# A change to a kernel

A Trainium2 kernel in raw Bass. Each change is traced through the code before it is run; then its result is given, and at the end why.

## The inputs

From the reference program:

~~~python
kernel_name = 'mk_conv_preact_d2_conv_nchw128_4916a9'
~~~

The reference program's inputs, by name, type and shape:

~~~text
x: float32 [8, 128, 256, 256]
L0_conv_w_c1: float32 [128, 512]
L0_conv_b_c1: float32 [128]
L0_conv_bn1_g: float32 [128]
L0_conv_bn1_b: float32 [128]
L0_conv_dw_w: float32 [128, 1, 3, 3]
L0_conv_dw_b: float32 [128]
L0_conv_gn_g: float32 [128]
L0_conv_gn_b: float32 [128]
L0_conv_pw1_w: float32 [128, 128]
L0_conv_pw1_b: float32 [128]
L0_conv_pw2_w: float32 [128, 128]
L0_conv_pw2_b: float32 [128]
L0_conv_w_c2: float32 [512, 128]
L0_conv_b_c2: float32 [512]
L0_conv_bn2_g: float32 [512]
L0_conv_bn2_b: float32 [512]
L1_conv_kernel: float32 [4, 4]
~~~

## The kernel

This version passes the check below. Parts that the changes do not touch are left out, as marked.

~~~python
import numpy as np
import concourse.bass as bass
from concourse import mybir
from contextlib import ExitStack
F32 = mybir.dt.float32
F32R = mybir.dt.float32r
BF16 = mybir.dt.bfloat16
ALU = mybir.AluOpType
ACT = mybir.ActivationFunctionType
AX = mybir.AxisListType
B, C, H, W = 8, 128, 256, 256
HW = H * W
# ... lines 13 to 17 left out
BANK = 512
TAPS = 9
BN_W = 6
V_BC1, V_BN1G, V_BN1B, V_DWB, V_GNG, V_GNB, V_PW1B, V_PW2B = range(8)
V_BC2, V_BN2G, V_BN2B, V_DWW = 8, 12, 16, 20
V_ALL = V_DWW + TAPS
# ... lines 24 to 30 left out
K_QM = K_M48 + 48
# ... lines 32 to 52 left out
class Chain:
    def __init__(self, engine, semaphore, base=0):
        self.engine, self.semaphore, self.base, self.n = engine, semaphore, base, 0
    def link(self, instruction):
        self.n += 1
        instruction.then_inc(self.semaphore, 1)
        self.engine.wait_ge(self.semaphore, self.base + self.n)
def build(nc, x, vec, wc1, pw1, pw2, wc2, kern, halo_k, const, out):
# ... lines 61 to 63 left out
    with ExitStack() as keep:
        def sbk(name, shape, dt=F32):
            return keep.enter_context(nc.sbuf_tensor(name, shape, dt))
        V = sbk("vectors", [128, V_ALL])
# ... lines 68 to 74 left out
        keepers = dict(sem=sem, V=V, KR=KR, neg_half=neg_half,
                       x_gmean=x_gmean, x_cmean=x_cmean, z_sum=z_sum, z_sq=z_sq)
        phase_conv1(nc, keepers, x, vec, wc1, kern, halo_k, const, z_d)
        K = sbk("constants", [128, K_ALL])
        n128 = sbk("mean_over_channels", [128, 128])
        quarter = sbk("quarter", [128, 128])
        gram = sbk("gram", [128, C + 1])
        keepers.update(K=K, n128=n128, quarter=quarter, gram=gram)
# ... lines 83 to 94 left out
STR = 4
AGAIN = CH1 - RES
ZP = 6
# ... lines 98 to 114 left out
STREAM = [item for item in numbered(LOAD_ORDER) if item[0] != "a"]
# ... lines 116 to 118 left out
def phase_conv1(nc, kp, x, vec, wc1, kern, halo_k, const, z_d):
    V = kp["V"]
    CW = ROWS1 * W
    ZW = CW // 4
    with ExitStack() as ctx:
        sb = lambda name, shape, dt=F32: ctx.enter_context(nc.sbuf_tensor(name, shape, dt))
        ps = lambda name, shape: ctx.enter_context(nc.psum_tensor(name, shape, F32))
# ... lines 126 to 141 left out
        bias = sb("z_bias", [128, 1])
        zp = [ps(f"z_psum{i}", [128, ZW]) for i in range(ZP)]
        small = ps("small1", [128, 4])
# ... lines 145 to 165 left out
        def wait_loaded(engine, b, kind, i, last):
            if kind == "a":
                engine.wait_ge(s_home[i], b * 16 + 16)
                return
            if last:
                at = i
                engine.wait_ge(s_flow[at % STR], (FILLS0 + (B - 1) * FILLS + at // STR + 1) * 16)
            else:
                at = STREAM_AT[(kind, i)]
                batch = b if kind == "r" else b - 1
                engine.wait_ge(s_flow[at % STR], batch * (FILLS * 16) + (FILLS0 + at // STR + 1) * 16)
        @block.sync
        def _(sp):
            for dst, src in ((g4[:], const[:, K_G4:K_G4 + C]), (V[:], vec), (w_sub, wc1), (kp["KR"][:], kern)):
                sp.dma_start(dst, src).then_inc(s_const, 16)
            def fetch(b, kind, i, slot):
                dst, done = (home[:, i, :], s_home[i]) if kind == "a" else (flow[:, slot, :], s_flow[slot])
# ... lines 183 to 194 left out
            def body(b, first):
                nxt = b + 1
                now = nxt - 1
                for kind, i in numbered(LOAD_ORDER):
                    into, less = (now, 0) if kind == "r" else (nxt, 1)
# ... lines 200 to 204 left out
                    if at >= STR:
                        before = STREAM[at - STR]
                        wait_taken(into, less - (before[0] == "s"), *before)
                    elif first:
                        wait_taken(into, less, *flowing[at - STR])
                    else:
                        before = STREAM[at - STR]
                        wait_taken(into, less + (before[0] != "s"), *before)
# ... lines 213 to 216 left out
            for i in range(AGAIN):
                if i >= STR:
                    wait_taken(B - 1, 0, "r", i - STR)
                else:
                    before = STREAM[i - STR]
                    wait_taken(B - 1, before[0] != "s", *before)
# ... lines 223 to 231 left out
        def _(dve):
            dve.wait_ge(s_const, 16 * 4)
            pair = w_sub.rearrange("p (a b) o -> p a b o", b=2)
            nc.vector.tensor_tensor(t_ab[:, 0:2, :], pair[:, :, 0, :], pair[:, :, 1, :], ALU.add).then_inc(s_prep, 1)
# ... lines 236 to 239 left out
            nc.vector.tensor_tensor(wp[:, :, 0, :], tp[:, :, 0, :], tp[:, :, 1, :], ALU.add).then_inc(s_prep, 1)
# ... lines 241 to 244 left out
            def count(b, q, prologue):
# ... lines 246 to 252 left out
                for k in range(CW // BANK):
                    piece = (home if kind == "a" else flow)[:, at, k * BANK:(k + 1) * BANK]
                    ins = nc.vector.bn_stats(stats[:, q * (CW // BANK) + k, :], piece)
                ins.then_inc(s_stat, 1)
            def fold(b):
# ... lines 258 to 266 left out
                ch.link(nc.vector.scalar_tensor_tensor(d[:], d[:], d[:], mv[:, 1:2], ALU.mult, ALU.add))
# ... lines 268 to 270 left out
                nc.vector.tensor_scalar(ve[:], small[:, 1:2], EPS, None, ALU.add).then_inc(s_ve, 1)
# ... lines 272 to 275 left out
                nc.vector.tensor_scalar(bias[:], small[:, 2:3], -1.0, None, ALU.mult).then_inc(s_bias, 1)
                assert ch.n == LINKS1
            for q in range(CH1):
                count(0, q, True)
            with dve.Fori(0, B - 1) as b:
                fold(b)
                for q in range(CH1):
                    count(b + 1, q, False)
            fold(B - 1)
        @block.tensor
        def _(pe):
            pe.wait_ge(s_const, 16 * 4)
            def body(b, last):
# ... lines 289 to 293 left out
                for p in range(4):
                    ins = nc.tensor.matmul(small[:, 2:3], w_f[:, p, :], negb[:], start=(p == 0), stop=(p == 3))
                ins.then_inc(s_bmm, 1)
                for q, (kind, i) in enumerate(CONVS):
# ... lines 298 to 302 left out
                    for half in range(ZW // BANK):
                        rows = slice(half * 4, half * 4 + 4)
                        for p in range(4):
                            ins = nc.tensor.matmul(zp[q % ZP][:, half * BANK:(half + 1) * BANK],
                                                   w_f[:, p, :], px[:, p // 2, p % 2, rows, :],
                                                   start=(p == 0), stop=(p == 3))
                    ins.then_inc(s_conv, 1)
# ... lines 310 to 313 left out
        def _(act):
# ... lines 315 to 317 left out
            with act.Fori(0, B) as b:
                act.wait_ge(s_bias, b + 1)
                for q, (kind, i) in enumerate(CONVS):
                    act.wait_ge(s_conv, b * CH1 + q + 1)
                    act.wait_ge(s_zst[q % ZT], b * 16 * (CH1 // ZT) + 16 * (q // ZT + 1))
                    nc.scalar.activation(zt[:, q % ZT, :], zp[q % ZP][:], ACT.Identity, bias=bias[:],
                                         accum_out=kp["z_sum"][:, bass.ds(b * CH1 + q, 1)]).then_inc(s_evac, 1)
                    act.wait_ge(s_evac, b * CH1 + q + 1)
                    nc.scalar.activation(zp[q % ZP][:], zp[q % ZP][:], ACT.Square, bias=bias[:],
                                         accum_out=kp["z_sq"][:, bass.ds(b * CH1 + q, 1)]).then_inc(s_sq, 1)
                    chunk = chunk_of(kind, i)
                    act.dma_start(zv[bass.ds(b, 1), :, chunk * ZW:(chunk + 1) * ZW].rearrange("b c n -> c (b n)"),
                                  zt[:, q % ZT, :]).then_inc(s_zst[q % ZT], 16)
            for i in range(ZT):
                act.wait_ge(s_zst[i], 16 + 16 * B * CH1 // ZT)
R2 = 8
UNIT2 = R2 * W2
HALF = BANK
STEPS = H2 // R2
ALL2 = B * STEPS
# ... lines 338 to 344 stand in the diff
LAG_TAPS = 2
LAG_STATS = 3
# ... lines 347 to 357 stand in the diff
for unit in range(ALL2):
    DVE_BEFORE.append(DVE_BEFORE[-1] + split_of(unit)[1])
    ACT_BEFORE.append(ACT_BEFORE[-1] + split_of(unit)[2])
    ADD_BEFORE.append(ADD_BEFORE[-1] + split_of(unit)[2] - 1)
PRODUCTS = [(e, n) for e in range(ALL2) for n in range(split_of(e)[2])]
def phase_mix(nc, kp, pw1, pw2, const, z_d, u_d):
    K, V, n128, neg_half = kp["K"], kp["V"], kp["n128"], kp["neg_half"]
    gram = kp["gram"]
    with ExitStack() as ctx:
        sb = lambda name, shape, dt=F32: ctx.enter_context(nc.sbuf_tensor(name, shape, dt))
        ps = lambda name, shape: ctx.enter_context(nc.psum_tensor(name, shape, F32))
        sem = kp["sem"]
        ring = sb("h_ring", [128, R2 * RING + 2, W2 + 2])
        o_buf = sb("depthwise_out", [128, O_SLOTS, UNIT2])
        z_in = sb("z_in", [128, LOADED, UNIT2])
        h_in = sb("h_in", [128, LOADED, UNIT2])
        diag = sb("tap_diagonals", [128, PE_MOST, C])
# ... lines 375 to 381 stand in the diff
        bst = sb("o_stats", [128, HALVES, BN_W])
        mv = sb("o_mean_var", [128, 2])
        waiter = sb("waiter2", [128, 1])
        t = sb("small_columns", [128, 10])
# ... lines 386 to 394 stand in the diff
        s_id = sem("identity_loaded")
        s_zero = sem("ring_edges_zeroed")
        s_fill = sem("gap_rows_zeroed")
        s_lk = sem("vector_link2")
        s_lk_tap = sem("tap_link")
        s_lk_ln = sem("layer_norm_link")
        s_pow = sem("pow_wanted2")
        s_rs = sem("rstd_ready2")
        s_bn1 = sem("bn1_ready")
        s_z = [sem(f"z_loaded{i}") for i in range(LOADED)]
        s_h = sem("h_rows_ready")
        s_hst = [sem(f"h_stored{i}") for i in range(8)]
        s_hin = [sem(f"h_loaded{i}") for i in range(LOADED)]
        s_dw = sem("dw_psum_ready")
        s_pr = sem("tap_products_ready")
        s_add = sem("tap_products_added")
        s_oo = sem("depthwise_complete")
        s_o = sem("o_stats_done")
        s_lnm = sem("ln_columns_ready")
        s_lna = sem("ln_average_ready")
        s_ln = sem("pw1_folded_ready")
        s_lnb = sem("pw1_bias_product")
        s_b1 = sem("pw1_bias_ready")
        s_p1 = sem("pw1_ready")
        s_g1 = sem("gelu1_ready")
        s_p2 = sem("pw2_ready")
        s_u = sem("u_ready")
        s_tr = sem("u_transposed_psum")
        s_ut = sem("u_transposed_sbuf")
        s_gm = sem("gram_half_done")
        s_gacc = sem("gram_added")
        s_ust = [sem(f"u_stored{i}") for i in range(LOADED)]
        zv = z_d.rearrange("c b n -> b c n")
        uv = u_d.rearrange("c b n -> b c n")
        block = ctx.enter_context(nc.Block())
        def place_of(e):
            return e // STEPS * (STEPS + 1) + e % STEPS
        def last_reader(at):
            b, j = divmod(at, STEPS + 1)
            return b * STEPS + min(j + 1, STEPS - 1) if j < STEPS else min((b + 1) * STEPS, ALL2 - 1)
        def wait_place(engine, at):
            if at < RING:
                return
            engine.wait_ge(s_oo, last_reader(at - RING) + 1)
            b, j = divmod(at - RING, STEPS + 1)
            if j < STEPS:
                e = b * STEPS + j
                engine.wait_ge(s_hst[e % 8], 16 * (e // 8 + 1))
        def tap(k, e, first=0, rows=R2):
            kh, kw = k // 3, k % 3
            r = place_of(e) % RING * R2 + kh + first
            return ring[:, r:r + rows, kw:kw + W2]
        def rows_of(e):
            r = 1 + place_of(e) % RING * R2
            return ring[:, r:r + R2, 1:1 + W2]
        def wait_rows(engine, e):
            if e % STEPS == STEPS - 1:
                engine.wait_ge(s_h, e + 1)
# ... lines 453 to 460 stand in the diff
        def _(sp):
            sp.dma_start(K[:, 0:C], const[:, 0:C]).then_inc(s_id, 16)
            def part(d, e):
                b, j = divmod(e, STEPS)
                return d[b, :, j * UNIT2:(j + 1) * UNIT2]
            def load_z(e):
                if e >= LOADED:
                    sp.wait_ge(s_h, e - LOADED + 1)
                sp.dma_start(z_in[:, e % LOADED, :], part(zv, e)).then_inc(s_z[e % LOADED], 16)
            def store_h(e):
                sp.wait_ge(s_h, e + 1)
# ... lines 472 to 482 stand in the diff
            sp.dma_start(w1[:], pw1).then_inc(s_w, 16)
            sp.dma_start(w2[:], pw2).then_inc(s_w, 16)
            sp.dma_start(K[:, C:], const[:, C:]).then_inc(s_w, 16)
            for p in range(ALL2 + LEAVE + 1):
                l = p - LEAVE
                if p + 2 < ALL2:
                    load_z(p + 2)
                if 0 <= p - 1 < ALL2:
                    store_h(p - 1)
                if 0 <= l + 2 < ALL2:
                    load_h(l + 2)
                if 0 <= l - 1:
                    store_u(l - 1)
            sp.wait_ge(s_w, 48)
            for i in range(LOADED):
                sp.wait_ge(s_ust[i], 16 * len(range(i, ALL2, LOADED)))
        @block.gpsimd
        def _(pool):
            pool.memset(ring[:, 0:1, :], 0.0).then_inc(s_zero, 1)
            pool.memset(ring[:, 1:R2 * RING + 2, 0:W2 + 2:W2 + 1], 0.0).then_inc(s_zero, 1)
            pool.memset(u_tr[:, :, :, C:C + 1], 1.0).then_inc(s_zero, 1)
            pool.memset(n128[:], 1.0 / C).then_inc(s_zero, 1)
            pool.memset(kp["quarter"][:], 1.0 / GRP).then_inc(s_zero, 1)
            def gap(b):
                at = b * (STEPS + 1) + STEPS
                wait_place(pool, at)
                r = 1 + at % RING * R2
                if at % RING == 0:
                    pool.memset(ring[:, R2 * RING + 1, :], 0.0)
                if at % RING == RING - 1:
                    pool.memset(ring[:, 0, :], 0.0)
                pool.memset(ring[:, r:r + R2:R2 - 1, :], 0.0).then_inc(s_fill, 1)
            def power(n):
                pool.wait_ge(s_pow, n)
                nc.gpsimd.tensor_tensor(t[:, 3:4], t[:, 2:3], neg_half[:, 0:1], ALU.pow).then_inc(s_rs, 1)
            def sum_products(e, n):
                first = products[:, ACT_BEFORE[e] % PR_SLOTS, :]
                pool.wait_ge(s_pr, ACT_BEFORE[e] + n + 1)
                if n > 1:
                    pool.wait_ge(s_add, ADD_BEFORE[e] + n - 1)
                nc.gpsimd.tensor_tensor(first, first, products[:, (ACT_BEFORE[e] + n) % PR_SLOTS, :],
                                        ALU.add).then_inc(s_add, 1)
            power(1)
            for e in range(ALL2):
# ... lines 527 to 536 stand in the diff
                nc.gpsimd.tensor_tensor(o, o, products[:, ACT_BEFORE[e] % PR_SLOTS, :], ALU.add).then_inc(s_oo, 1)
            power(B + 1)
        @block.vector
        def _(dve):
            N = float(B * HW2)
            lk = Chain(dve, s_lk)
            lk.link(nc.vector.memset(gram[:], 0.0))
            lk.link(nc.vector.reduce_sum(t[:, 0:1], kp["z_sum"][:], AX.X))
            lk.link(nc.vector.reduce_sum(t[:, 1:2], kp["z_sq"][:], AX.X))
            lk.link(nc.vector.tensor_scalar(t[:, 0:2], t[:, 0:2], 1.0 / N, None, ALU.mult))
            lk.link(nc.vector.tensor_tensor(t[:, 4:5], t[:, 0:1], t[:, 0:1], ALU.mult))
            lk.link(nc.vector.tensor_tensor(t[:, 4:5], t[:, 1:2], t[:, 4:5], ALU.subtract))
            nc.vector.tensor_scalar(t[:, 2:3], t[:, 4:5], EPS, None, ALU.add).then_inc(s_pow, 1)
            lk.link(nc.vector.tensor_tensor(t[:, 5:6], t[:, 0:1], V[:, V_BC1:V_BC1 + 1], ALU.add))
            lk.link(nc.vector.tensor_tensor(t[:, 6:7], V[:, V_BC1:V_BC1 + 1], t[:, 5:6], ALU.subtract))
            dve.wait_ge(s_rs, 1)
            lk.link(nc.vector.tensor_tensor(bn1_a[:], t[:, 3:4], V[:, V_BN1G:V_BN1G + 1], ALU.mult))
            nc.vector.scalar_tensor_tensor(bn1_d[:], t[:, 6:7], bn1_a[:], V[:, V_BN1B:V_BN1B + 1],
                                           ALU.mult, ALU.add).then_inc(s_bn1, 1)
            dve.wait_ge(s_id, 16)
            for k in range(PE_MOST):
# ... lines 558 to 588 stand in the diff
                nc.vector.memset(waiter[:], 0.0)
                ln.link(nc.vector.bn_aggr(mv[:], bst[:].rearrange("p a b -> p (a b)")))
                ln.link(nc.vector.tensor_tensor(t[:, 0:1], mv[:, 0:1], V[:, V_DWB:V_DWB + 1], ALU.add))
                nc.vector.scalar_tensor_tensor(t[:, 1:2], t[:, 0:1], t[:, 0:1], mv[:, 1:2],
# ... lines 593 to 600 stand in the diff
            def norm_fold(b):
                if b == 0:
                    dve.wait_ge(s_w, 48)
                dve.wait_ge(s_rs, b + 2)
                ln.link(nc.vector.tensor_tensor(t[:, 6:7], t[:, 3:4], V[:, V_GNG:V_GNG + 1], ALU.mult))
                ln.link(nc.vector.tensor_scalar(w1f[:, b % 2, :], w1[:], t[:, 6:7], None, ALU.mult))
                nc.vector.scalar_tensor_tensor(t[:, 7:8], t[:, 8:9], t[:, 6:7], V[:, V_GNB:V_GNB + 1],
                                               ALU.mult, ALU.add).then_inc(s_ln, 1)
            def norm_bias(b):
                dve.wait_ge(s_lnb, b + 1)
                nc.vector.tensor_tensor(b1[:, b % 2:b % 2 + 1], tr_p[:, 0:1], V[:, V_PW1B:V_PW1B + 1],
                                        ALU.add).then_inc(s_b1, 1)
            def add_gram(b):
                dve.wait_ge(s_gm, (b + 1) * HALVES)
# ... lines 615 to 692 stand in the diff
                    pe.wait_ge(s_gacc, m // HALVES)
                for q in range(4):
                    ins = nc.tensor.matmul(g_p[:, 0:C + 1], u_tr[:, m % 2, q, 0:C], u_tr[:, m % 2, q, :],
# ... lines 696 to 728 stand in the diff
            act.wait_ge(s_zero, 2)
            def gelu_first(e):
                act.wait_ge(s_z[e % LOADED], 16 * (e // LOADED + 1))
                at = place_of(e)
                wait_place(act, at)
                rows = by_rows(z_in[:, e % LOADED, :])
                if at % RING == RING - 1:
                    nc.scalar.activation(ring[:, 0, 1:1 + W2], rows[:, R2 - 1, :], ACT.Gelu,
                                         scale=bn1_a[:], bias=bn1_d[:])
                if at % RING == 0 and at > 0:
# ... lines 739 to 754 stand in the diff
                nc.scalar.activation(u_tr[:, m % 2, :, 0:C], tr_p[:].rearrange("p (q c) -> p q c", c=C),
                                     ACT.Copy).then_inc(s_ut, 1)
            def tap_product(e, n):
                if n == 0:
                    wait_rows(act, e)
                i = ACT_BEFORE[e] + n
                if i >= PR_SLOTS:
                    e0, n0 = PRODUCTS[i - PR_SLOTS]
                    if n0 == 0:
                        act.wait_ge(s_oo, e0 + 1)
                    else:
                        act.wait_ge(s_add, ADD_BEFORE[e0] + n0)
                k = TAPS - split_of(e)[2] + n
# ... lines 768 to 789 stand in the diff
XW = ROWS3 * W
XS = 4
US = 4
YS = 8
KS = 4
AHEAD3 = 2
LAG_SPLIT = 3
LAG_BLUR = 4
LAG_LOAD = AHEAD3 + 1
LAG_STORE = AHEAD3 + LAG_BLUR + 1
LAG_SEAM = LAG_STORE + 2
PADW = W + 4
QUAD = 4
NQ = NG // QUAD
LINKS_GN = 7
FIRST, SECOND, MIDDLE, DRAIN, END = range(5)
def group_at(b, phase, k, lag):
# ... lines 807 to 809 left out
def phase_tail(nc, kp, wc2, x, u_d, y_d, out):
    K, V, neg_half, gram, quarter = kp["K"], kp["V"], kp["neg_half"], kp["gram"], kp["quarter"]
# ... lines 812 to 814 left out
    with ExitStack() as ctx:
        sb = lambda name, shape, dt=F32: ctx.enter_context(nc.sbuf_tensor(name, shape, dt))
        ps = lambda name, shape: ctx.enter_context(nc.psum_tensor(name, shape, F32))
# ... lines 818 to 826 left out
        u_t = sb("u_in", [128, US, UW])
# ... lines 828 to 854 left out
        cv = [ps(f"conv2_psum{s}", [128, BANK]) for s in range(4)]
        bl = [ps(f"blur_psum{t}", [128, GRP, W]) for t in range(2)]
        small = cv[2]
        s_w = sem("conv2_weights_loaded")
# ... lines 859 to 866 left out
        s_u = [sem(f"u_in_loaded{i}") for i in range(US)]
# ... lines 868 to 902 left out
        def phases(engine, body):
            body(0, FIRST)
            body(1, SECOND)
            with engine.Fori(2, B) as b:
# ... lines 907 to 910 left out
        def _(sp):
            sp.dma_start(w[:], wc2).then_inc(s_w, 16)
            def load_unit(b, k):
                sp.wait_ge(s_sq, b * UNITS + k + 1)
                sp.dma_start(u_t[:, k % US, :],
                             uv[bass.ds(b, 1), :, k * UW:(k + 1) * UW].rearrange("b c n -> c (b n)")
                             ).then_inc(s_u[k % US], 16)
# ... lines 918 to 921 left out
            def load_group(b, k):
# ... lines 923 to 928 left out
                slot = g % YS
                sp.wait_ge(s_st[slot], b * (32 * NG // YS) - 32 * NG // YS + 32 * (g // YS) + 32)
                for t in range(2):
                    sp.dma_start(y_t[:, slot, t], yr[bass.ds(n * GRP, GRP), t * 128:(t + 1) * 128, :].rearrange(
                        "c p w -> p c w")).then_inc(s_in[slot], 16)
# ... lines 934 to 970 left out
        def _(pool):
            for y in (y_hi, y_lo):
                for cols in (slice(0, 2), slice(2 + W, PADW)):
                    pool.memset(y[:, :, :, cols].bitcast(F32), 0.0).then_inc(s_set, 1)
            for y in (seam_hi, seam_lo):
                for cols in (slice(0, 2), slice(2 + W, PADW)):
# ... lines 977 to 979 left out
            def rests(b, phase, k):
# ... lines 981 to 987 left out
                for t in range(2):
                    part = slice(t * GRP, (t + 1) * GRP)
# ... lines 990 to 1005 left out
        def _(dve):
# ... lines 1007 to 1022 left out
            b2 = V[:, V_BC2:V_BC2 + 4]
            lk.link(nc.vector.tensor_tensor(t4[:, 0, :], cv[3][:, 0:4], b2, ALU.add))
            nc.vector.tensor_scalar(t4[:, 1, :], cv[3][:, 4:8], EPS, None, ALU.add).then_inc(s_v, 1)
            lk.link(nc.vector.tensor_tensor(t4[:, 3, :], b2, t4[:, 0, :], ALU.subtract))
            for kw in range(4):
                for kh in range(4):
                    for to, first, cols in ((band, K_TM, 128), (sband, K_SM, 48)):
# ... lines 1030 to 1034 left out
                        else:
                            lk.link(nc.vector.scalar_tensor_tensor(to[:, kw, :], mask, scalar, to[:, kw, :],
                                                                   ALU.mult, ALU.add))
# ... lines 1038 to 1041 left out
            nc.vector.tensor_scalar(d_t[:, 4 * C:8 * C], band_lo[:].bitcast(F32).rearrange("p k m -> p (k m)"), 0.0, None,
                                    ALU.not_equal, ALU.add, accum_out=rest_n[:]).then_inc(s_v, 1)
            dve.wait_ge(s_rs, 1)
            lk.link(nc.vector.tensor_tensor(bn2_a[:], t4[:, 2, :], V[:, V_BN2G:V_BN2G + 4], ALU.mult))
            lk.link(nc.vector.tensor_tensor(t4[:, 4, :], t4[:, 3, :], bn2_a[:], ALU.mult))
            nc.vector.tensor_tensor(bn2_d[:], t4[:, 4, :], V[:, V_BN2B:V_BN2B + 4], ALU.add).then_inc(s_bn2, 1)
            dve.wait_ge(s_p, 5)
            nc.vector.tensor_copy(rest_i[:], cv[0][0:1, 0:1]).then_inc(s_ready, 1)
            def pairs(b, k):
                for p in range(2):
                    dve.wait_ge(s_ge, b * (4 * UNITS) + 4 * k + 2 * p + 2 + 4)
                    for m, op in enumerate((ALU.add, ALU.subtract)):
                        ins = nc.vector.tensor_tensor(sums_t[:, 2 * m + p, :], g_t[:, k % 2, p, :], cv[2 * p + 1][:], op)
                    ins.then_inc(s_s1, 1)
            def quads(b, k):
# ... lines 1057 to 1059 left out
                for e, op in enumerate((ALU.add, ALU.subtract)):
                    ins = nc.vector.tensor_tensor(dv[:, :, e], sv[:, :, 0], sv[:, :, 1], op)
                ins.then_inc(s_s2, 1)
            def residual(b, k):
                i = k % XS
                dve.wait_ge(s_x[i], b * (16 * UNITS // XS) + 16 * (k // XS) + 16)
                dve.wait_ge(s_s2, b * UNITS + k + 1)
                nc.vector.scalar_tensor_tensor(x_t[:, i, :], d_t[:], 0.5, x_t[:, i, :],
                                               ALU.mult, ALU.add).then_inc(s_y, 1)
            def take(b, k, t):
# ... lines 1070 to 1072 left out
                nc.vector.scalar_tensor_tensor(y_t[:, g % YS, t], bl[t][:], rs_b[:, bass.ds(n, 1)],
                                               y_t[:, g % YS, t], ALU.mult, ALU.add).then_inc(s_ev, 1)
            def take_seam(b, k):
# ... lines 1076 to 1079 left out
                nc.vector.scalar_tensor_tensor(keep_t[:, q % KS, :], small[0:48, 0:W], rs_s[:, bass.ds(at, 1)],
                                               keep_t[:, q % KS, :], ALU.mult, ALU.add).then_inc(s_sev, 1)
            def body(b, phase):
# ... lines 1083 to 1085 left out
                for k in range(LAG_BLUR if phase == END else UNITS):
                    if phase <= MIDDLE:
                        pairs(b, k)
                    if done and k == 1:
# ... lines 1090 to 1094 left out
                        gl.link(nc.vector.scalar_tensor_tensor(st[:, 2:3], st[:, 0:1], 2.0 / NCH, st[:, 1:2],
                                                               ALU.mult, ALU.add))
# ... lines 1097 to 1099 left out
                    if done and k == 2:
                        dve.wait_ge(s_grs, b)
                        dve.wait_ge(s_gl, b * LINKS_GN)
                        for j, col in enumerate((9, 8)):
                            nc.vector.tensor_scalar(spread[:, j, :], K[:, K_GM:K_GM + NG], st[:, col:col + 1],
                                                    None, ALU.mult)
                            ins = nc.vector.tensor_scalar(spread_s[:, j, :], K[:, K_QM:K_QM + NQ], st[:, col:col + 1],
                                                          None, ALU.mult)
                        ins.then_inc(s_gsp, 1)
                    if phase <= MIDDLE:
                        quads(b, k)
                        residual(b, k)
                    if done and k == 1:
# ... lines 1113 to 1115 left out
                        nc.vector.scalar_tensor_tensor(st[:, 7:8], small[:, 1:2], EPS, st[:, 6:7],
                                                       ALU.add, ALU.subtract).then_inc(s_gve, 1)
# ... lines 1118 to 1135 left out
        def _(pe):
            pe.wait_ge(s_w, 16)
# ... lines 1138 to 1144 left out
            for s in range(4):
                nc.tensor.matmul(cv[3][:, s:s + 1], w[:, s * C:(s + 1) * C], mean_u[:], start=True, stop=True)
                ins = nc.tensor.matmul(cv[3][:, 4 + s:5 + s], prod[:, s * C:(s + 1) * C], ones[:], start=True, stop=True)
            ins.then_inc(s_p, 1)
# ... lines 1149 to 1154 left out
            def convolve(b, phase, k):
                pe.wait_ge(s_u[k % US], b * (16 * UNITS // US) + 16 * (k // US) + 16)
                for s in range(4):
# ... lines 1158 to 1168 left out
                    nc.tensor.matmul(cv[s][:], w[:, s * C:(s + 1) * C], u_t[:, k % US, :],
                                     start=True, stop=True).then_inc(s_mm, 1)
            def blur(b, k, t, products):
# ... lines 1172 to 1177 left out
                for m, (wt, y) in enumerate(products):
                    if m == 1:
                        pe.wait_ge(s_lo, 2 * at + t + 1)
                    for kw in range(4):
                        for c in range(2):
                            ch = t * GRP + 2 * c
                            ins = nc.tensor.matmul(bl[t][:, 2 * c:2 * c + 2, :], wt[:, kw, :],
# ... lines 1185 to 1187 left out
                ins.then_inc(s_t, 1)
            def seam(b, phase, k, products):
# ... lines 1190 to 1199 left out
                for m, (wt, y) in enumerate(products):
                    for kw in range(4):
                        ins = nc.tensor.matmul(small[0:48, 0:W], wt[:, kw, :], y[:, kw:kw + W],
                                               start=(m == 0 and kw == 0),
                                               stop=(m == len(products) - 1 and kw == 3))
                ins.then_inc(s_smm, 1)
# ... lines 1206 to 1247 left out
        def _(act):
# ... lines 1249 to 1258 left out
            def gelus(b, k):
                act.wait_ge(s_s1, b * (2 * UNITS) + 2 * k + 2)
                for s in range(4):
# ... lines 1262 to 1264 left out
                    nc.scalar.activation(to, cv[s][:], ACT.Gelu, scale=bn2_a[:, s:s + 1],
                                         bias=bn2_d[:, s:s + 1], **more).then_inc(s_ge, 1)
            def finish(b, k):
# ... lines 1268 to 1272 left out
                nc.scalar.activation(junk[:], x_t[:, i, :], ACT.Square, bias=neg_gm[:, bass.ds(b, 1)],
                                     accum_out=y_sq[:, bass.ds(b, 1), k]).then_inc(s_sq, 1)
            def split(b, phase, k):
# ... lines 1276 to 1278 left out
                slot = g % YS
                act.wait_ge(s_in[slot], b * (32 * NG // YS) - 32 * NG // YS + 32 * (g // YS) + 32)
# ... lines 1281 to 1286 left out
                src = y_t[:, slot].rearrange("p t c w -> p (t c) w")
                nc.scalar.activation(y_hi[:, h, :, 2:2 + W], src, ACT.Identity,
                                     bias=nm_b[:, bass.ds(n, 1)]).then_inc(s_hi, 1)
                nc.scalar.activation(y_c[:], src, ACT.Identity,
                                     bias=nm_b[:, bass.ds(n, 1)]).then_inc(s_c, 1)
            def split_seam(b, phase, k):
# ... lines 1293 to 1297 left out
                nc.scalar.activation(seam_hi[:, 2:2 + W], seam_t[:, q % 2, :], ACT.Identity,
                                     bias=nm_s[:, bass.ds(at, 1)]).then_inc(s_shi, 1)
                nc.scalar.activation(seam_c[:], seam_t[:, q % 2, :], ACT.Identity,
                                     bias=nm_s[:, bass.ds(at, 1)]).then_inc(s_sc, 1)
# ... lines 1302 to 1355 left out
~~~

## The check

Each version is built for the chip and then run in the instruction-level simulator with its race detector on. The run must end, and the outputs must be finite and agree with the reference within bounds. A version can fail by a data race, a semaphore race, a deadlock, NaN or inf, wrong values, a read of memory that it has not written, or a refusal by the build. The simulator fills memory that was never written with NaN and refuses most reads of bytes that still belong to an earlier tile.

## Change 1, to the kernel above

~~~diff
--- before.py
+++ after.py
@@ -338,7 +338,7 @@
 HALVES = 2 * STEPS
 RING = 6
 O_SLOTS = 19
-PR_SLOTS = 6
+PR_SLOTS = 7
 LOADED = 3
 LEAVE = 21
 ALONE = LEAVE - 2
@@ -347,11 +347,11 @@
 LAG_COLUMNS = LAG_STATS - 1
 LAG_NORM = LAG_COLUMNS + 1
 LAG_BIAS = LAG_NORM + 1
-FIRST_TAPS = (3, 3, 3)
-STEADY_TAPS = (1, 4, 4)
-PE_MOST = max(FIRST_TAPS[0], STEADY_TAPS[0])
+FIRST_TAPS = ((4, 3, 2), (3, 4, 2))
+STEADY_TAPS = ((1, 5, 3), (1, 4, 4), (2, 4, 3), (1, 4, 4))
+PE_MOST = 4
 def split_of(e):
-    return FIRST_TAPS if e < ALONE else STEADY_TAPS
+    return FIRST_TAPS[e % 2] if e < ALONE else STEADY_TAPS[e % 4]
 DVE_BEFORE = [0]
 ACT_BEFORE = [0]
 ADD_BEFORE = [0]
@@ -375,7 +375,7 @@
         w1 = sb("pw1_weights", [128, C])
         w1f = sb("pw1_folded", [128, 2, C])
         w2 = sb("pw2_weights", [128, C])
-        v_t = sb("gelu1_out", [128, 2, UNIT2])
+        v_t = sb("gelu1_out", [128, 2, HALF])
         products = sb("tap_products", [128, PR_SLOTS, UNIT2])
         u_t = sb("u_tile", [128, LOADED, UNIT2])
         u_tr = sb("u_transposed", [128, 2, 4, C + 1])
@@ -386,9 +386,9 @@
         bn1_a = sb("bn1_scale", [128, 1])
         bn1_d = sb("bn1_shift", [128, 1])
         b1 = sb("pw1_bias", [128, 2])
-        dw_p = ps("dw_psum", [128, UNIT2])
-        p1_p = ps("pw1_psum", [128, UNIT2])
-        p2_p = ps("pw2_psum", [128, UNIT2])
+        dw_p = [ps(f"dw_psum{i}", [128, UNIT2]) for i in range(2)]
+        p1_p = ps("pw1_psum", [128, HALF])
+        p2_p = ps("pw2_psum", [128, HALF])
         tr_p = ps("transpose_psum", [128, BANK])
         g_p = ps("gram_psum", [128, BANK])
         s_w = sem("pw_weights_loaded")
@@ -453,8 +453,6 @@
                 engine.wait_ge(s_fill, e // STEPS + 1)
             else:
                 engine.wait_ge(s_h, e + 2)
-        def tap_psum(e):
-            return p2_p if e < ALONE and e % 2 == 1 else dw_p
         def by_rows(flat):
             return flat.rearrange("p (r c) -> p r c", c=W2)
         @block.sync
@@ -472,11 +470,11 @@
                 sp.dma_start(by_rows(part(zv, e)), rows_of(e)).then_inc(s_hst[e % 8], 16)
             def load_h(l):
                 if l >= LOADED:
-                    sp.wait_ge(s_u, l - LOADED + 1)
+                    sp.wait_ge(s_u, 2 * (l - LOADED + 1))
                 sp.wait_ge(s_hst[l % 8], 16 * (l // 8 + 1))
                 sp.dma_start(h_in[:, l % LOADED, :], part(zv, l)).then_inc(s_hin[l % LOADED], 16)
             def store_u(l):
-                sp.wait_ge(s_u, l + 1)
+                sp.wait_ge(s_u, 2 * l + 2)
                 sp.dma_start(part(uv, l), u_t[:, l % LOADED, :]).then_inc(s_ust[l % LOADED], 16)
             load_z(0)
             load_z(1)
@@ -527,10 +525,10 @@
                 b, j = divmod(e, STEPS)
                 if j == STEPS - 4:
                     gap(b)
+                if j == 1 and b >= 1:
+                    power(b + 1)
                 for n in range(1, split_of(e)[2]):
                     sum_products(e, n)
-                    if n == 1 and j == 1 and b >= 1:
-                        power(b + 1)
                 pool.wait_ge(s_add, ADD_BEFORE[e + 1])
                 pool.wait_ge(s_lk_tap, DVE_BEFORE[e + 1])
                 o = o_buf[:, e % O_SLOTS, :]
@@ -558,31 +556,32 @@
                 nc.vector.tensor_scalar(diag[:, k, :], K[:, K_ID:K_ID + C], V[:, V_DWW + k:V_DWW + k + 1],
                                         None, ALU.mult).then_inc(s_bn1, 1)
             taps = Chain(dve, s_lk_tap)
-            def residual(l):
+            def residual(m):
+                l, half = divmod(m, 2)
                 slot = l % LOADED
-                dve.wait_ge(s_p2, l + 1)
+                at = slice(half * HALF, (half + 1) * HALF)
+                dve.wait_ge(s_p2, m + 1)
                 dve.wait_ge(s_hin[slot], 16 * (l // LOADED + 1))
                 if l >= LOADED:
                     dve.wait_ge(s_ust[slot], 16 * (l // LOADED))
                     dve.wait_ge(s_tr, 2 * (l - LOADED) + 2)
-                nc.vector.scalar_tensor_tensor(u_t[:, slot, :], p2_p[:], V[:, V_PW2B:V_PW2B + 1],
-                                               h_in[:, slot, :], ALU.add, ALU.add).then_inc(s_u, 1)
+                nc.vector.scalar_tensor_tensor(u_t[:, slot, at], p2_p[:], V[:, V_PW2B:V_PW2B + 1],
+                                               h_in[:, slot, at], ALU.add, ALU.add).then_inc(s_u, 1)
             def add_tap(e, n):
                 on_pe, on_dve, _ = split_of(e)
                 if n == 0:
                     dve.wait_ge(s_dw, 2 * e + 2)
                 if n == on_dve - 1 and e >= O_SLOTS:
-                    dve.wait_ge(s_p1, e - O_SLOTS + 1)
-                acc = tap_psum(e)[:]
+                    dve.wait_ge(s_p1, 2 * (e - O_SLOTS) + 2)
+                acc = dw_p[e % 2][:]
                 to = o_buf[:, e % O_SLOTS, :] if n == on_dve - 1 else acc
                 k = on_pe + n
                 taps.link(nc.vector.scalar_tensor_tensor(by_rows(to), tap(k, e), V[:, V_DWW + k:V_DWW + k + 1],
                                                          by_rows(acc), ALU.mult, ALU.add))
-            def statistics(e):
+            def statistics(e, half):
                 dve.wait_ge(s_oo, e + 1)
-                for half in range(2):
-                    nc.vector.bn_stats(bst[:, 2 * e % HALVES + half, :],
-                                       o_buf[:, e % O_SLOTS, half * HALF:(half + 1) * HALF]).then_inc(s_o, 1)
+                nc.vector.bn_stats(bst[:, 2 * e % HALVES + half, :],
+                                   o_buf[:, e % O_SLOTS, half * HALF:(half + 1) * HALF]).then_inc(s_o, 1)
             ln = Chain(dve, s_lk_ln)
             def norm_columns(b):
                 dve.wait_ge(s_o, (b + 1) * HALVES)
@@ -593,8 +592,8 @@
                                                ALU.mult, ALU.add).then_inc(s_lnm, 1)
             def norm_variance(b):
                 dve.wait_ge(s_lna, b + 1)
-                ln.link(nc.vector.tensor_copy(t[:, 4:5], p1_p[:, 0:1]))
-                ln.link(nc.vector.scalar_tensor_tensor(t[:, 5:6], t[:, 4:5], t[:, 4:5], p1_p[:, 1:2],
+                ln.link(nc.vector.tensor_copy(t[:, 4:5], tr_p[:, 0:1]))
+                ln.link(nc.vector.scalar_tensor_tensor(t[:, 5:6], t[:, 4:5], t[:, 4:5], tr_p[:, 1:2],
                                                        ALU.mult, ALU.subtract))
                 nc.vector.tensor_scalar(t[:, 2:3], t[:, 5:6], -1.0, EPS, ALU.mult, ALU.add).then_inc(s_pow, 1)
                 ln.link(nc.vector.tensor_tensor(t[:, 8:9], V[:, V_DWB:V_DWB + 1], t[:, 4:5], ALU.subtract))
@@ -615,78 +614,73 @@
                 nc.vector.tensor_tensor(gram[:], gram[:], g_p[:, 0:C + 1], ALU.add).then_inc(s_gacc, 1)
                 dve.wait_ge(s_gacc, b + 1)
             for p in range(LAG_TAPS, ALL2 + LEAVE + 2):
-                l, e = p - LEAVE, p - LAG_TAPS
+                l, e, f = p - LEAVE, p - LAG_TAPS, p - LAG_STATS
                 b, j = divmod(p, STEPS)
-                tapping = e < ALL2
-                if j == LAG_BIAS and 1 <= b <= B:
-                    norm_bias(b - 1)
-                if 0 <= l < ALL2:
-                    residual(l)
+                on_dve = split_of(e)[1] if e < ALL2 else 0
+                normal = 1 <= b <= B
+                leaving = 0 <= l < ALL2
+                if leaving:
+                    residual(2 * l)
+                if j == LAG_BIAS and normal:
+                    norm_fold(b - 1)
+                for n in range(min(on_dve, 2)):
+                    add_tap(e, n)
+                if 0 <= f < ALL2:
+                    statistics(f, 0)
+                if leaving:
+                    residual(2 * l + 1)
                 if l >= STEPS and (l - 1) % STEPS == 0:
                     add_gram((l - 1) // STEPS - 1)
-                if j == LAG_NORM and 1 <= b <= B:
+                if j == LAG_NORM and normal:
                     norm_variance(b - 1)
-                if tapping:
-                    add_tap(e, 0)
-                if 0 <= p - LAG_STATS < ALL2:
-                    statistics(p - LAG_STATS)
-                if j == LAG_COLUMNS and 1 <= b <= B:
+                if j == LAG_BIAS and normal:
+                    norm_bias(b - 1)
+                for n in range(2, on_dve):
+                    add_tap(e, n)
+                if 0 <= f < ALL2:
+                    statistics(f, 1)
+                if j == LAG_COLUMNS and normal:
                     norm_columns(b - 1)
-                if j == LAG_NORM and 1 <= b <= B:
-                    norm_fold(b - 1)
-                if tapping:
-                    for n in range(1, split_of(e)[1]):
-                        add_tap(e, n)
         @block.tensor
         def _(pe):
             pe.wait_ge(s_bn1, 1 + PE_MOST)
             pe.wait_ge(s_zero, 5)
-            def taps_step(e):
-                wait_rows(pe, e)
-                before = e - 2 if e < ALONE else e - 1
-                if before >= 0:
-                    pe.wait_ge(s_lk_tap, DVE_BEFORE[before + 1])
+            def taps_half(e, half):
+                if half == 0:
+                    wait_rows(pe, e)
+                    if e >= 2:
+                        pe.wait_ge(s_lk_tap, DVE_BEFORE[e - 1])
                 count = split_of(e)[0]
-                for half in range(2):
-                    for k in range(count):
-                        ins = nc.tensor.matmul(tap_psum(e)[:, half * HALF:(half + 1) * HALF], diag[:, k, :],
-                                               tap(k, e, half * R2 // 2, R2 // 2),
-                                               start=(k == 0), stop=(k == count - 1))
-                    ins.then_inc(s_dw, 1)
-            def pw2_step(l):
-                pe.wait_ge(s_g1, l + 1)
-                if l >= 1:
-                    pe.wait_ge(s_u, l)
-                else:
-                    pe.wait_ge(s_lk_tap, DVE_BEFORE[ALONE])
-                for half in range(2):
-                    at = slice(half * HALF, (half + 1) * HALF)
-                    ins = nc.tensor.matmul(p2_p[:, at], w2[:], v_t[:, l % 2, at], start=True, stop=True)
-                ins.then_inc(s_p2, 1)
-            def pw1_step(l):
-                if l >= 1:
-                    pe.wait_ge(s_g1, l)
-                if l % STEPS == 0:
-                    pe.wait_ge(s_ln, l // STEPS + 1)
-                for half in range(2):
-                    at = slice(half * HALF, (half + 1) * HALF)
-                    ins = nc.tensor.matmul(p1_p[:, at], w1f[:, l // STEPS % 2, :], o_buf[:, l % O_SLOTS, at],
-                                           start=True, stop=True)
-                ins.then_inc(s_p1, 1)
-            def transpose_half(l, half):
-                m = 2 * l + half
-                pe.wait_ge(s_u, l + 1)
+                for k in range(count):
+                    ins = nc.tensor.matmul(dw_p[e % 2][:, half * HALF:(half + 1) * HALF], diag[:, k, :],
+                                           tap(k, e, half * R2 // 2, R2 // 2),
+                                           start=(k == 0), stop=(k == count - 1))
+                ins.then_inc(s_dw, 1)
+            def pw2_half(m):
+                pe.wait_ge(s_g1, m + 1)
+                if m >= 1:
+                    pe.wait_ge(s_u, m)
+                nc.tensor.matmul(p2_p[:], w2[:], v_t[:, m % 2, :], start=True, stop=True).then_inc(s_p2, 1)
+            def pw1_half(m):
+                l, half = divmod(m, 2)
+                if m >= 1:
+                    pe.wait_ge(s_g1, m)
+                if m % HALVES == 0:
+                    pe.wait_ge(s_ln, m // HALVES + 1)
+                nc.tensor.matmul(p1_p[:], w1f[:, m // HALVES % 2, :],
+                                 o_buf[:, l % O_SLOTS, half * HALF:(half + 1) * HALF],
+                                 start=True, stop=True).then_inc(s_p1, 1)
+            def transpose_half(m):
+                l, half = divmod(m, 2)
+                pe.wait_ge(s_u, m + 1)
                 if m >= 1:
                     pe.wait_ge(s_ut, m)
-                if half == 0 and (l + 2) % STEPS == 0 and l + 2 < ALL2:
-                    pe.wait_ge(s_b1, (l + 2) // STEPS + 1)
                 for q in range(4):
                     at = half * HALF + q * C
                     ins = nc.tensor.transpose(tr_p[:, q * C:(q + 1) * C], u_t[:, l % LOADED, at:at + C],
                                               K[:, K_ID:K_ID + C])
                 ins.then_inc(s_tr, 1)
-            def gram_half(l, half):
-                m = 2 * l + half
+            def gram_half(m):
                 j = m % HALVES
                 pe.wait_ge(s_ut, m + 1)
                 if j == 0 and m > 0:
@@ -696,33 +690,37 @@
                                            start=(j == 0 and q == 0), stop=(j == HALVES - 1 and q == 3))
                 ins.then_inc(s_gm, 1)
             for p in range(LAG_TAPS, ALL2 + LEAVE + 2):
-                l = p - LEAVE
+                e = p - LAG_TAPS
                 b, j = divmod(p, STEPS)
-                if 0 <= l < ALL2:
-                    pw2_step(l)
-                if j == LAG_BIAS and 1 <= b <= B:
-                    if b == 1:
-                        pe.wait_ge(s_w, 48)
-                    pe.wait_ge(s_ln, b)
-                    if l >= 1:
-                        pe.wait_ge(s_ut, 2 * l - 2)
-                    nc.tensor.matmul(tr_p[:, 0:1], w1[:], t[:, 7:8], start=True, stop=True).then_inc(s_lnb, 1)
-                if 0 <= l + 1 < ALL2:
-                    pw1_step(l + 1)
-                if 0 <= l - 1 < ALL2:
-                    transpose_half(l - 1, 0)
-                if 0 <= l - 2:
-                    gram_half(l - 2, 1)
-                if j == LAG_NORM and 1 <= b <= B:
-                    pe.wait_ge(s_lnm, b)
-                    if l + 2 >= 1:
-                        pe.wait_ge(s_g1, l + 2)
-                    nc.tensor.matmul(p1_p[:, 0:2], n128[:], t[:, 0:2], start=True, stop=True).then_inc(s_lna, 1)
-                if p - LAG_TAPS < ALL2:
-                    taps_step(p - LAG_TAPS)
-                if 0 <= l - 1 < ALL2:
-                    transpose_half(l - 1, 1)
-                    gram_half(l - 1, 0)
+                for half in range(2):
+                    m = 2 * (p - LEAVE) + half
+                    now = half == 1 and 1 <= b <= B
+                    if 0 <= m < 2 * ALL2:
+                        pw2_half(m)
+                    if j == LAG_BIAS and now:
+                        if b == 1:
+                            pe.wait_ge(s_w, 48)
+                        pe.wait_ge(s_ln, b)
+                        if m >= 2:
+                            pe.wait_ge(s_ut, m - 1)
+                        nc.tensor.matmul(tr_p[:, 0:1], w1[:], t[:, 7:8], start=True, stop=True).then_inc(s_lnb, 1)
+                    if 0 <= m + 1 < 2 * ALL2:
+                        pw1_half(m + 1)
+                    if j == LAG_NORM and now:
+                        pe.wait_ge(s_lnm, b)
+                        if m >= 2:
+                            pe.wait_ge(s_ut, m - 1)
+                        nc.tensor.matmul(tr_p[:, 0:2], n128[:], t[:, 0:2], start=True, stop=True).then_inc(s_lna, 1)
+                    if e < ALL2:
+                        taps_half(e, half)
+                    if 0 <= m - 1 < 2 * ALL2:
+                        if j == LAG_NORM and now:
+                            pe.wait_ge(s_pow, b + 1)
+                        if j == LAG_BIAS and now:
+                            pe.wait_ge(s_b1, b)
+                        transpose_half(m - 1)
+                    if 0 <= m - 3 < 2 * ALL2:
+                        gram_half(m - 3)
         @block.scalar
         def _(act):
             act.wait_ge(s_bn1, 1)
@@ -739,16 +737,15 @@
                     nc.scalar.activation(ring[:, R2 * RING + 1, 1:1 + W2], rows[:, 0, :], ACT.Gelu,
                                          scale=bn1_a[:], bias=bn1_d[:])
                 nc.scalar.activation(rows_of(e), rows, ACT.Gelu, scale=bn1_a[:], bias=bn1_d[:]).then_inc(s_h, 1)
-            def gelu_second(l):
-                b = l // STEPS
-                act.wait_ge(s_p1, l + 1)
-                if l >= 2:
-                    act.wait_ge(s_p2, l - 1)
-                if l % STEPS == 0:
+            def gelu_second(m):
+                b = m // HALVES
+                act.wait_ge(s_p1, m + 1)
+                if m >= 2:
+                    act.wait_ge(s_p2, m - 1)
+                if m % HALVES == 0:
                     act.wait_ge(s_b1, b + 1)
-                nc.scalar.activation(v_t[:, l % 2, :], p1_p[:], ACT.Gelu, bias=b1[:, b % 2:b % 2 + 1]).then_inc(s_g1, 1)
-            def evacuate(l, half):
-                m = 2 * l + half
+                nc.scalar.activation(v_t[:, m % 2, :], p1_p[:], ACT.Gelu, bias=b1[:, b % 2:b % 2 + 1]).then_inc(s_g1, 1)
+            def evacuate(m):
                 act.wait_ge(s_tr, m + 1)
                 if m >= 2:
                     act.wait_ge(s_gm, m - 1)
@@ -768,22 +765,22 @@
                 nc.scalar.activation(by_rows(products[:, i % PR_SLOTS, :]), tap(k, e), ACT.Copy,
                                      scale=V[:, V_DWW + k:V_DWW + k + 1]).then_inc(s_pr, 1)
             for p in range(ALL2 + LEAVE + 2):
-                l, e = p - LEAVE, p - LAG_TAPS
-                tapping = 0 <= e < ALL2
+                m, e = 2 * (p - LEAVE), p - LAG_TAPS
+                products_now = split_of(e)[2] if 0 <= e < ALL2 else 0
+                if 0 <= m < 2 * ALL2:
+                    gelu_second(m)
                 if p < ALL2:
                     gelu_first(p)
-                if tapping:
-                    for n in range(2):
-                        tap_product(e, n)
-                if 0 <= l + 1 < ALL2:
-                    gelu_second(l + 1)
-                if 0 <= l - 1 < ALL2:
-                    evacuate(l - 1, 0)
-                if tapping:
-                    for n in range(2, split_of(e)[2]):
-                        tap_product(e, n)
-                if 0 <= l - 1 < ALL2:
-                    evacuate(l - 1, 1)
+                if 0 <= m - 2 < 2 * ALL2:
+                    evacuate(m - 2)
+                if products_now:
+                    tap_product(e, 0)
+                if 0 <= m + 1 < 2 * ALL2:
+                    gelu_second(m + 1)
+                if 0 <= m - 1 < 2 * ALL2:
+                    evacuate(m - 1)
+                for n in range(1, products_now):
+                    tap_product(e, n)
 ROWS3 = 8
 UNITS = H // ROWS3
 UW = ROWS3 * W // 4
~~~

### Trace

1. The diff, hunk by hunk.
 - `PR_SLOTS` 6→7 (products ring).
 - Tap splits become per-unit; `PE_MOST` 3→4 (diag).
 - `v_t` is halved to [128,2,512].
 - `dw_p` becomes two 2-bank tensors; `p1_p` and `p2_p` become one bank each; `tap_psum` goes.
 - SP waits on `s_u` are doubled.
 - Pool: `power` moves before the sums.
 - DVE: residual and statistics go by half; `norm_variance` reads `tr_p`; the order changes.
 - PE: pw2 and pw1 go by half, transpose and gram, already by half, take `m`; the variance matmul moves to `tr_p`, with a new wait on `s_pow`, and the wait on `s_b1` moves.
 - ACT: gelu_second goes by half and evacuate, already by half, takes `m`, in a new order.

2. Space. `UNIT2` is 1024 (two halves of 512), so STEPS=16, ALL2=128, HALVES=32. PSUM: dw 2+2, p1 1, p2 1, tr 1, g 1 = 8 banks, the limit exactly. SBUF: products +4096, `v_t` −4096, diag +512, net +512 bytes. The phase's printed tensors come to about 182.5 KB of about 212,800 bytes. The keepers' total depends on `K_ALL`, which is left out, so it cannot be formed; the growth is small.

3. Splits. (4,3,2), (3,4,2), (1,5,3), (1,4,4), (2,4,3) all sum to 9. Taps run 0..on_pe−1 on PE, `on_pe + n` on DVE, `TAPS - split[2] + n` on ACT: each tap once. `diag` has indices 0..3, and PE waits `1 + PE_MOST` = 5, which is one bn1_d increment plus four diagonals.

4. Products ring. From e=19 the counts alternate 4,3,4,3, so two units make 7, and from e=21 product (e,n) reuses the slot of (e−2,n). For n=0 ACT waits `s_oo` ≥ e−1, after Pool's last read of that sum; for n>0 it waits `s_add` ≥ ADD_BEFORE[e−2]+n. Boundary: e=19 has i=38..41, taking 31..34 = (15,1),(16,0),(16,1),(17,0); e=20 takes (17,1),(18,0),(18,1). `PRODUCTS` computes these, and all are earlier units. Pool's chained sums keep their `s_add` wait.

5. `dw_p`. Unit e writes `dw_p[e % 2]`; at half 0 PE waits `DVE_BEFORE[e - 1]`, all DVE taps of units 0..e−2. Could PE hit a bank DVE is using? DVE is on e−1, the other pair of banks. DVE starts e only after `s_dw` ≥ 2e+2, both halves. This closes.

6. p1/p2/v_t rings. pw1_half(m) waits `s_g1` ≥ m (gelu m−1 has read p1_p). pw2_half(m) waits `s_g1` ≥ m+1 and `s_u` ≥ m (residual m−1 has read p2_p). gelu_second(m) waits `s_p2` ≥ m−1 before rewriting `v_t[m%2]`. Each single buffer is guarded. `w1f` for m=32(b−1) is used at p=16b+4, half 1, with `s_ln` ≥ b; fold(b−1) gives exactly b. o_buf slot reuse: e=p−2 waits `s_p1` ≥ 2(e−19)+2, both halves of unit e−19=l, made by PE in half 0 of the same step.

7. `tr_p`, now shared by transposes, the variance matmul and the bias matmul. At j=3, half 1, m=2l+1: the last transpose was m−2, and its evacuation makes `s_ut` = m−1, which is the wait. After the matmul DVE reads under `s_lna`; the next transpose waits `s_pow` ≥ b+1, incremented after both linked reads of `tr_p`. At j=4 `s_ut` ≥ m−1 comes before the matmul and `s_b1` ≥ b before the next transpose.

8. Does b=1 skip these guards? p=19 gives m=−3 and p=20 gives m=−1, so no transpose and no `s_pow` or `s_b1` wait runs. The bias matmul at p=20 waits `s_ln` ≥ 1; fold waits `s_rs` ≥ 2, behind `s_pow` 2, behind the variance reads. The first transpose(0) at p=21 waits `s_u` ≥ 1, which needs pw2_half(0), then gelu_second(0), then `s_b1` ≥ 1, then norm_bias's read. It is ordered all the way.

9. Deadlock, general step p, by hand. ACT gelu_second(2l) needs pw1_half(2l), from PE step p−1 half 1. PE half 0: pw2(2l), pw1(2l+1), then taps need `s_h` ≥ p at most (gelu_first(p−1)); transpose(2l−1) needs `s_u` 2l (DVE p−1) and evacuate(2l−2) (ACT p, after gelu_first(p)); gram(2l−3) needs `s_ut` ≥ 2l−2, the preceding step's evacuation. ACT evacuate(2l−2) needs transpose(2l−2) and gram(2l−4), both PE p−1 half 1. ACT gelu_second(2l+1) needs pw1(2l+1). PE half 1 needs residual(2l), DVE's first action in step p. DVE `add_tap(e,0)` needs taps_half(e,1), which waits on nothing DVE does later. ACT evacuate(2l−1) needs transpose(2l−1) and gram(2l−3), PE half 0. No cycle.

10. The special steps. p=16b+3: DVE statistics(16b,0) needs Pool unit 16b, whose products are in ACT step p−1 and whose taps are in DVE step p−1. norm_variance needs `s_lna`, issued by PE before taps_half(e,1) and behind `s_lnm` from DVE p−1. Pool at e=16b+1 now sits in `power(b + 1)` until norm_variance; does that need Pool's sums of 16b+1? No: the earliest user is statistics(16b+1,0) at p=16b+4. ACT needs that unit's `s_oo` only at e=16b+3. p=16b+4: norm_fold needs `s_rs` b+1, already reachable, and precedes `add_tap`; PE's `s_ln` wait before taps_half(e,1) is therefore satisfied. norm_bias follows `s_lnb`. For b=8 the closing `power(B + 1)` serves p=131/132.

11. Ring reuse. gelu_first(p) needs at most `s_oo` ≥ p−3 (for p=16b+j, j≤3), Pool unit p−4, from DVE step p−2. Gap at e=16b+12 needs `s_oo` ≥ 16b+12, already given.

12. Gram. DVE add_gram(k−1) at l=16k+1 needs gram(32k−1), PE half 0 of that step; gram(32k), at the end of half 1, waits `s_gacc` ≥ k. add_gram follows residual(2l+1), whose pw2 is earlier in half 1. Last: transpose(255) and evacuate(255) at p=149, gram(255) at p=150 half 0, add_gram(7) at p=150 (l=129). The range ends at 150 inclusive.

13. SP. load_h(l) waits `s_u` ≥ 2(l−2), both residual halves of l−3; store_u(l) waits 2l+2. residual keeps `s_ust` and `s_tr` ≥ 2(l−3)+2 before overwriting the `u_t` slot. Totals at the end are unchanged in form.

14. Statistics and small columns. `s_o` is still two per unit; norm_columns at p=16b+2 follows statistics(16b−1,1), giving 32b. t[:,7:8] is rewritten only after norm_bias has waited `s_lnb`, and t[:,0:2] only after `s_lna`. fold reads t[:,8:9] behind the `ln` link. Operands: one PSUM tensor input per DVE instruction, fp32 writes to PSUM, each matmul output within one bank. Legal.

15. Weighing. No fault was found. The riskiest new access is the variance matmul into `tr_p` between transposes, closed by `pe.wait_ge(s_ut, m - 1)` before it and `pe.wait_ge(s_pow, b + 1)` after it. What remains is the unseen keeper space and a cycle overlooked in the reordering. The forecast is that the version passes.

Verdict before the run: it passes the check (chance of passing: 88 in 100).

### Result

The version failed with a data race.

~~~text
RaceCondition: Single-core race (core 0)
WRITE(h_ring) without proper synchronization with prior op READ(h_ring) which is PE instruction #1073, but this WRITE is only synchronized with PE instructions through #1072.
Prior Instruction I-7816 :  PE Matmult wait:S[h_rows_ready]>=2 out=[dt.float32@dw_psum0_set:[[1024, 128], [1, 512]]] in=[dt.float32@h_ring_set:[[6500, 128], [130, 4], [1, 128]], dt.float32@tap_diagonals_set:[[512, 128], [1, 128]]] start_tensor_calc=True stop_tensor_calc=False tile_size=(128, 128) tile_position=(0, 0) 
Current Instruction I-12676 : ACT Activation wait:S[z_loaded2]>=32 out=[dt.float32@h_ring_set+1:[[6500, 128], [1, 128]]] in=[dt.float32@z_in_set+2944:[[3072, 128], [1, 128]], dt.float32@bn1_shift_set:[[1, 128], [1, 1]], dt.float32@bn1_scale_set:[[1, 128], [1, 1]], 0] func=ActivationFunctionType.Gelu 
~~~

## Trying a fix

The current line writes `h_ring` at offset 1, which is ring row 0. It reads `z_in` at 2944 = 2·1024 + 7·128 under `z_loaded2` >= 32, so it is `gelu_first(5)`. The prior line is the k=0, half 0 matmul of unit 0, which reads row 0. `wait_place` returns without a wait for `at` = 5. The old version was ordered by accident: with six slots of three products, unit 2 waited for `s_oo` >= 1 in ACT step 4. Now each early unit has two products, and with `PR_SLOTS` = 7 the first such wait is product 7, (3,1), in step 5 after `gelu_first(5)`. The row-0 write needs unit 0 finished. `wait_place` already owns this rule for later laps, where `last_reader(at - RING)` covers the halo reader; only the first lap lacks it. Row `R2 * RING + 1` is first written at place 6, which waits.

~~~diff
--- before.py
+++ after.py
@@ -435,4 +435,6 @@
         def wait_place(engine, at):
             if at < RING:
+                if at == RING - 1:
+                    engine.wait_ge(s_oo, 1)
                 return
             engine.wait_ge(s_oo, last_reader(at - RING) + 1)
~~~

`s_oo` >= 1 follows Pool's wait on the DVE taps of unit 0, which follow `s_dw` >= 2, so every PE read of row 0 precedes the write. No cycle arises: unit 0 needs `s_h` >= 2 and the ACT products of step 2, all before step 5. Pool's `gap` starts at place 16 and never takes the branch. No space or count changes. The remaining risk is another accidental ordering lost in the change, hidden behind this first message. Chance of passing: 86 in 100.

The patched version passed the check.

The run confirms that the added wait closes the reported race and that the check finds no further fault behind it; the patched version was not run on a chip. It cures the fault and keeps the whole change. `gelu_first(5)` can no longer overlap unit 0's last taps or Pool's sum, though row 0 needs only the kh=0 reads. The wait could also stand in `gelu_first`, before the write of `ring[:, 0, 1:1 + W2]`. "Row `R2 * RING + 1` is first written at place 6" is false: `pool.memset(ring[:, 1:R2 * RING + 2, 0:W2 + 2:W2 + 1], 0.0)` writes its edge columns earlier.

## Why change 1 failed

A wrap copy may overwrite a halo row only after the row's last reader, in the first lap too. The rule comes from the code and the message. The Trainium skill's overview calls engines independent and unsynced access a real hazard. A chip may therefore feed unit 0 a wrong top row if PE lags; not run.

The trace in hindsight. Step 11 fell short: "gelu_first(p) needs at most `s_oo` ≥ p−3" is a true bound, but it was used only against deadlock. The step did not ask whether `wait_place` supplies a wait for every overwrite, the first wrap copy included.

Step 4 examined the products ring only from e=19 on and only for its own slots. Running its first trips under the old and the new counts would have shown the first slot wait moving from before `gelu_first(5)` to after it. The `FIRST_TAPS` line alone moves it: with two products a unit, even six slots put the first such wait at product 6, (3,0), which also comes after `gelu_first(5)` in step 5.

Step 15 ranked the `tr_p` accesses as riskiest and never named `h_ring`. The counts in steps 3 and 4 stand on recount; the fault lies in what was left unvisited. Step 6 has a harmless slip: PE makes only the second half of unit l, `pw1_half(2l+1)`, in half 0 of the same step; the first half comes from half 1 of the step before, as step 9 has it.

To carry over. When a change alters a ring's slot count or the number of items per step, list which waits on that engine move later, and check every other buffer's overwrites, first ones and wrap copies included, that had no wait of their own and relied on them.
